# A change to a kernel

A Trainium2 kernel in raw Bass. Each change is traced through the code before it is run; then its result is given, and at the end why.

## The inputs

From the reference program:

~~~python
kernel_name = 'mk_gnn_ffn_d1_gnn_r8_b2c252'
~~~

The reference program's inputs, by name, type and shape:

~~~text
x: float32 [6250, 256]
src: int32 [200000]
dst: int32 [200000]
L0_gnn_W: float32 [256, 256]
L0_gnn_att_src: float32 [4, 64]
L0_gnn_att_dst: float32 [4, 64]
L0_gnn_bias: float32 [256]
L0_ffn_router_w1: float32 [256, 128]
L0_ffn_router_b1: float32 [128]
L0_ffn_router_w2: float32 [128, 6]
L0_ffn_router_b2: float32 [6]
L0_ffn_expert_w1: float32 [6, 256, 256]
L0_ffn_expert_b1: float32 [6, 256]
L0_ffn_expert_w2: float32 [6, 256, 256]
L0_ffn_expert_b2: float32 [6, 256]
L0_ffn_expert_w3: float32 [6, 256, 256]
L0_ffn_expert_b3: float32 [6, 256]
~~~

## The kernel

This version passes the check below. Parts that the changes do not touch are left out, as marked.

~~~python
from contextlib import ExitStack
import concourse.bass as bass
from concourse import mybir
N_NODES, DIM, N_EDGES = 6250, 256, 200000
HEADS, HEAD_DIM = 4, 64
EXPERTS, ROUTER_H = 6, 128
SLOPE, LN_EPS, SUM_EPS = 0.2, 1e-5, 1e-16
P = 128
NW = -(-N_NODES // P)
LAST_ROWS = N_NODES - (NW - 1) * P
TILES = 4
GE = TILES * P
NG = -(-N_EDGES // GE)
UNROLL = 6
STEPS = -(-(NG + NW - 1) // UNROLL) * UNROLL
CHUNKS = 4
assert STEPS <= CHUNKS * P and NG <= CHUNKS * P
HC = HEAD_DIM + 1
ROW = HEADS * HC
BIG = 1.0e30
CAP = 1.0e18
PAD_DST = 1 << 20
BW = 7
NB = NW // BW
BN = BW * P
HALF = BN // 2
def block_parts(has_next):
    order = []
    for e in range(EXPERTS):
        if has_next and e >= 2:
            order.append((("sum", "norm", "turn", "route")[e - 2], None))
        if has_next or e + 1 < EXPERTS:
            order.append(("h1", e + 1))
        order.append(("h2", e))
        if e:
            order.append(("out", e - 1))
    return order + [("out", EXPERTS - 1)]
def gnn_moe_program(nc, x, src, dst, gat_w, att_src, att_dst, gat_bias, r_w1, r_b1, r_w2, r_b2,
                    e_w1, e_b1, e_w2, e_b2, e_w3, e_b3, out):
    f32, i32, bf16 = mybir.dt.float32, mybir.dt.int32, mybir.dt.bfloat16
    ALU, ACT, AX = mybir.AluOpType, mybir.ActivationFunctionType, mybir.AxisListType
    src_pad = nc.dram_tensor("src_pad", [NG + 1, GE], i32, kind="Internal").ap()
    dst_pad = nc.dram_tensor("dst_pad", [NG + 1, GE], i32, kind="Internal").ap()
    node_rows = nc.dram_tensor("node_rows", [NW * P, ROW], f32, kind="Internal").ap()
    flag_rows = nc.dram_tensor("flag_rows", [CHUNKS * P, TILES, HEADS, P], f32, kind="Internal").ap()
    window_list = nc.dram_tensor("window_list", [CHUNKS * P], i32, kind="Internal").ap()
    with ExitStack() as ctx:
        def sb(name, cols, dt=f32, parts=P):
            return ctx.enter_context(nc.sbuf_tensor(name, [parts, cols], dt))
        def sem(name):
            return ctx.enter_context(nc.semaphore(name))
        def sems(name, n):
            return [sem(f"{name}{i}") for i in range(n)]
        acc = sb("acc", NW * ROW)
        state = sb("state", NW * 8)
        parts3 = sb("parts3", NW * 24, bf16)
        ident = sb("ident", P)
        ident_b = sb("ident_b", P, bf16)
        iota_b = sb("iota_b", P, bf16)
        waug = sb("waug", 2 * (ROW + HEADS))
        ew1, ew2, ew3 = (sb(f"ew{i}", EXPERTS * 2 * 256) for i in (1, 2, 3))
        eb1, eb2 = (sb(f"eb{i}", EXPERTS * 2) for i in (1, 2))
        eb3 = sb("eb3", EXPERTS * DIM)
        rw1, rb1, rw2, rb2 = sb("rw1", 2 * ROUTER_H), sb("rb1", 1), sb("rw2", EXPERTS), sb("rb2", EXPERTS)
        gbias = sb("gbias", DIM)
        eps = sb("eps", 1)
        arena = sb("arena", UNROLL * (TILES * ROW + 2 * TILES * P))
        rows_at, oh_at = 0, UNROLL * TILES * ROW
        ohb_at = oh_at + UNROLL * TILES * P
        oht_at = ohb_at + UNROLL * TILES * P // 2
        column_data = sb("column_data", 3 * CHUNKS * P * TILES)
        columns = column_data[:, :].rearrange("p (s c) -> p s c", c=3 * TILES)
        flag_ring = sb("flag_ring", UNROLL * P, parts=16)
        scan_ring = sb("scan_ring", UNROLL * P, parts=16)
        idx_ring = sb("idx_ring", UNROLL * TILES, i32)
        col_ring = sb("col_ring", UNROLL * 2 * TILES)
        seg_ring = sb("seg_ring", UNROLL * 16, bf16)
        part_ring = sb("part_ring", UNROLL * 24, bf16)
        top = sb("top", HEADS)
        top_e = sb("top_e", HEADS)
        top_l = sb("top_l", HEADS)
        fall = sb("fall", UNROLL * HEADS)
        keep = sb("keep", UNROLL * HEADS)
        zsum = sb("zsum", 16)
        zlr = sb("zlr", 16)
        zexp = sb("zexp", UNROLL * 16)
        wexp = sb("wexp", UNROLL * 16)
        windows = sb("windows", CHUNKS * P, i32, parts=1)
        def rows(u):
            return arena[:, rows_at + u * TILES * ROW:rows_at + (u + 1) * TILES * ROW]
        def onehot32(u):
            return arena[:, oh_at + u * TILES * P:oh_at + (u + 1) * TILES * P]
        def onehot(u):
            return arena[:, ohb_at + u * TILES * P // 2:ohb_at + (u + 1) * TILES * P // 2].bitcast(bf16)
        def onehot_t(u):
            return arena[:, oht_at + u * TILES * P // 2:oht_at + (u + 1) * TILES * P // 2].bitcast(bf16)
        dst_i = arena[:, 0:2048].bitcast(i32)
        src_i = arena[:, 2048:4096].bitcast(i32)
        rel_q = arena[:, 4096:6144]
        change = arena[:, 6144:8192 + 4]
        end_q = arena[:, 8200:10248]
        src_f = arena[:, 10248:12296]
        before = column_data[:, 0:2048]
        iota_step = column_data[:, 2048:2560]
        tri = column_data[:, 2560:2688]
        ones = column_data[:, 2688:2816]
        small = sb("small", 96)
        step_no = small[:, 0:4]
        width = small[:, 4:12].rearrange("p (c two) -> p c two", two=2)
        shifted = small[:, 12:16]
        cum = small[:, 16:20]
        found = small[:, 20:28]
        win_f = small[:, 28:32]
        neg_w = small[:, 32:36]
        prev_f = small[:, 36:44]
        ints = sb("ints", 40, i32)
        prev_first, prev_last = ints[:, 0:4], ints[:, 4:8]
        prev_first_w, prev_last_w = ints[:, 8:12], ints[:, 12:16]
        group_no, win_i, first_w = ints[:, 16:20], ints[:, 20:24], ints[:, 24:28]
        pads = sb("pads", 2 * GE, i32, parts=1)
        xn0 = [arena[:, 4096 + i * BW * DIM:4096 + (i + 1) * BW * DIM] for i in (0, 1)]
        xnt0 = arena[:, 7680:8192]
        attb, att_prod = arena[:, 8192:8704], arena[:, 8704:8960]
        least = sb("least", 24)
        ad_rest = sb("ad_rest", 2 * NW * HEADS)
        ynt = [arena[:, i * 2 * BN:(i + 1) * 2 * BN] for i in (0, 1)]
        h1t = [arena[:, (2 + i) * 2 * BN:(3 + i) * 2 * BN] for i in (0, 1)]
        h2t = [arena[:, (4 + i) * 2 * BN:(5 + i) * 2 * BN] for i in (0, 1)]
        xblk = [column_data[:, i * BW * DIM:(i + 1) * BW * DIM] for i in (0, 1)]
        y = [sb(f"y{i}", BW * DIM) for i in (0, 1)]
        yn = column_data[:, 2 * BW * DIM:3 * BW * DIM]
        rht = arena[:, 12 * BN:13 * BN]
        stats3 = sb("stats3", BW * 6)
        mv3 = [sb(f"mv3_{i}", BW * 2) for i in (0, 1)]
        std = [sb(f"std{i}", BW) for i in (0, 1)]
        rstd = [sb(f"rstd{i}", BW) for i in (0, 1)]
        rsum28 = sb("rsum28", BW * HEADS)
        gate = [sb(f"gate{i}", BW * EXPERTS) for i in (0, 1)]
        rt = sb("rt", 12 * BW * EXPERTS)
        rev = sb("rev", BW * EXPERTS)
        bank = [ctx.enter_context(nc.psum_tensor(f"bank{i}", [P, 512], f32)) for i in range(8)]
        gat_in, bounds_ready = sem("gat_in"), sem("bounds_ready")
        weights_in, xblk_in = sem("weights_in"), sems("xblk_in", 2)
        consts = sem("consts")
        const_step = sem("const_step")
        dve_link, act_prep = sem("dve_link"), sem("act_prep")
        pads_set = sem("pads_set")
        edges_copied, bounds_in = sem("edges_copied"), sem("bounds_in")
        cum_ps, before_set, found_ps, groups_set = sem("cum_ps"), sem("before_set"), sem("found_ps"), sem("groups_set")
        group_rows_in = sem("group_rows_in")
        sched_set, flags_out, windows_out, windows_in = sem("sched_set"), sem("flags_out"), sem("windows_out"), sem("windows_in")
        col_ps, col_copied = sem("col_ps"), sem("col_copied")
        x_in = sems("x_in", 2)
        p1_stats, p1_var, p1_std, p1_rstd, p1_xn = (sem(f"p1_{n}") for n in ("stats", "var", "std", "rstd", "xn"))
        p1_xt_ps, p1_xt, p1_h, p1_acc, p1_ad = (sem(f"p1_{n}") for n in ("xt_ps", "xt", "h", "acc", "ad"))
        least_turn, least_ps, least_row, least_all = sem("least_turn"), sem("least_ps"), sem("least_row"), sem("least_all")
        shifted_set, self_fall, self_weight = sem("shifted_set"), sem("self_fall"), sem("self_weight")
        node_rows_out, waug_set, init_set = sem("node_rows_out"), sem("waug_set"), sem("init_set")
        idx_ready = sem("idx_ready")
        rows_in = sems("rows_in", UNROLL)
        flags_in = sems("flags_in", UNROLL)
        (cols_set, onehot_set, onehot32_set, oht_ps, oht_set, score_ps, scanned, scan_ps, seg_set, px_ps, parts_set,
         top_set, tope_set, lr_set, newmax_set, fall_set, keep_set, max_stored, ex_ps, zsum_set, zlr_set,
         z_set, wexp_set, w_set, msg_set, agg_ps, scaled, added) = (
            sem(n) for n in ("cols_set onehot_set onehot32_set oht_ps oht_set score_ps scanned scan_ps seg_set px_ps "
                             "parts_set top_set tope_set lr_set newmax_set fall_set keep_set max_stored "
                             "ex_ps zsum_set zlr_set z_set wexp_set w_set msg_set agg_ps scaled added").split())
        p3_y, p3_stats, p3_var, p3_std, p3_rstd, p3_yn, p3_yt_ps, p3_yt, p3_rh_ps, p3_rh, p3_lg_ps = (
            sem(f"p3_{n}") for n in ("y", "stats", "var", "std", "rstd", "yn", "yt_ps", "yt", "rh_ps", "rh", "lg_ps"))
        p3_ex_in, p3_ex_out, p3_e2_in, p3_e2_out, p3_route = (
            sem(f"p3_{n}") for n in ("ex_in", "ex_out", "e2_in", "e2_out", "route"))
        h1_ps, h1_set, h2_ps, h2_set = sem("h1_ps"), sem("h1_set"), sem("h2_ps"), sem("h2_set")
        o_ps, o_used, b3_used = sem("o_ps"), sem("o_used"), sem("b3_used")
        block_done, out_sem = sem("block_done"), sem("out_sem")
        block = ctx.enter_context(nc.Block())
        N_BOUNDS = 8
        N_WEIGHTS = 4 + 3 * EXPERTS + 3 + 1
        @block.sync
        def _(sp):
            sp.wait_ge(pads_set, 2)
            flat_s = src_pad.rearrange("g e -> (g e)")
            flat_d = dst_pad.rearrange("g e -> (g e)")
            sp.dma_start(flat_d[GE:GE + N_EDGES], dst).then_inc(edges_copied, 16)
            sp.dma_start(flat_s[GE:GE + N_EDGES], src).then_inc(edges_copied, 16)
            tail = (NG + 1) * GE - GE - N_EDGES
# ... lines 186 to 189 left out
            def load_x(b, to, done):
                last = P if b < NB - 1 else LAST_ROWS
                sp.dma_start(to[:, 0:(BW - 1) * DIM].rearrange("p (t d) -> p t d", d=DIM),
                             x[b * BN:b * BN + (BW - 1) * P, :].rearrange("(t p) d -> p t d", p=P)).then_inc(done, 16)
                sp.dma_start(to[0:last, (BW - 1) * DIM:BW * DIM],
                             x[b * BN + (BW - 1) * P:b * BN + (BW - 1) * P + last, :]).then_inc(done, 16)
# ... lines 196 to 241 left out
            def load_flags(s, u):
                sp.dma_start(flag_ring[:, u * P:(u + 1) * P],
                             flag_rows[bass.ds(s, 1), :, :, :].rearrange("s j h e -> (s j h) e")).then_inc(flags_in[u], 16)
# ... lines 245 to 265 left out
        def _(pool):
            pool.memset(pads[0:1, 0:GE], 0).then_inc(pads_set, 1)
            pool.memset(pads[0:1, GE:2 * GE], PAD_DST).then_inc(pads_set, 1)
            pool.memset(ident[:, :], 0.0).then_inc(const_step, 1)
            pool.memset(ident_b[:, :], 0.0).then_inc(const_step, 1)
            pool.memset(tri, 1.0).then_inc(const_step, 1)
            pool.wait_ge(const_step, 3)
            for m in (ident, ident_b):
                pool.affine_select(out=m[:, :], in_=m[:, :], compare_op=ALU.not_equal, fill=1.0,
                                   base=0, pattern=[[-1, P]], channel_multiplier=1).then_inc(consts, 1)
            pool.affine_select(out=tri, in_=tri, compare_op=ALU.is_ge, fill=0.0,
                               base=0, pattern=[[1, P]], channel_multiplier=-1).then_inc(consts, 1)
            pool.iota(iota_b[:, :], [[1, P]], base=0, channel_multiplier=0,
                      allow_small_or_imprecise_dtypes=True).then_inc(consts, 1)
            pool.iota(iota_step, [[1, CHUNKS * P]], base=1, channel_multiplier=0,
                      allow_small_or_imprecise_dtypes=True).then_inc(consts, 1)
            pool.iota(step_no, [[P, CHUNKS]], base=1, channel_multiplier=1,
                      allow_small_or_imprecise_dtypes=True).then_inc(consts, 1)
            pool.iota(rev[:, :], [[0, BW], [-1, EXPERTS]], base=EXPERTS, channel_multiplier=0,
                      allow_small_or_imprecise_dtypes=True).then_inc(consts, 1)
            pool.memset(ones, 1.0).then_inc(consts, 1)
            pool.memset(eps[:, :], LN_EPS).then_inc(consts, 1)
# ... lines 288 to 293 left out
            def gather(u):
                for j in range(TILES):
                    pool.indirect_dma_start(rows(u)[:, j * ROW:(j + 1) * ROW], None, node_rows,
                                            bass.IndirectOffsetOnAxis(ap=idx_ring[:, u * TILES + j:u * TILES + j + 1], axis=0)
                                            ).then_inc(rows_in[u], 16)
# ... lines 299 to 301 left out
            with pool.Fori(1, STEPS // UNROLL) as it:
                for u in range(UNROLL):
                    pool.wait_ge(idx_ready, it * UNROLL + (u + 1))
                    pool.wait_ge(agg_ps, it * UNROLL + (u - UNROLL + 1))
                    pool.nop(nofuse=True)
                    gather(u)
        FIRST_IT, LAST_IT = 2, STEPS // UNROLL - 1
        def iterate(eng, body):
            for k in range(-1, FIRST_IT * UNROLL):
                body(k // UNROLL, k % UNROLL, lambda off: 0 <= k + off < STEPS)
            with eng.Fori(FIRST_IT, LAST_IT) as it:
                for u in range(UNROLL):
                    body(it, u, lambda off: True)
            for k in range(LAST_IT * UNROLL, STEPS + 2):
                body(k // UNROLL, k % UNROLL, lambda off: 0 <= k + off < STEPS)
        def iterate_blocks(eng, run):
            with eng.Fori(0, NB // 2) as it:
                for par in range(2):
                    run(it * 2 + par, par, True)
            run(NB - 1, (NB - 1) % 2, False)
        @block.scalar
        def _(act):
            act.wait_ge(consts, 9)
            def p1_std_of(b):
                act.wait_ge(p1_var, BW * (b + 1))
                act.activation(std[b % 2][:, :].unsqueeze(2), mv3[b % 2][:, :].rearrange("p (t two) -> p t two", two=2)[:, :, 1:2],
                               ACT.Sqrt, bias=eps[:, 0:1]).then_inc(p1_std, 1)
# ... lines 329 to 346 left out
            act.wait_ge(flags_out, 16 * CHUNKS * HEADS)
            act.wait_ge(windows_in, 16)
            def stage_columns(it, u):
                at = columns[:, bass.ds(it * UNROLL + u, 1), :]
                act.activation(idx_ring[:, u * TILES:(u + 1) * TILES], at[:, :, 2 * TILES:3 * TILES].rearrange("p s c -> p (s c)"),
                               ACT.Copy).then_inc(idx_ready, 1)
                act.activation(col_ring[:, u * 8:u * 8 + 8], at[:, :, 0:2 * TILES].rearrange("p s c -> p (s c)"),
                               ACT.Copy).then_inc(cols_set, 1)
            for u in range(2):
                stage_columns(0, u)
            seen = {}
            def window_of(it, u):
                return act.value_load(windows[0:1, bass.ds(it * UNROLL + u, 1)], min_val=0, max_val=NW - 1)
            def act_iter(it, u, on):
                k = it * UNROLL + u
                v = (u - 1) % UNROLL
                if on(-1):
                    act.wait_ge(fall_set, k)
                    act.activation(keep[:, v * HEADS:(v + 1) * HEADS], fall[:, v * HEADS:(v + 1) * HEADS], ACT.Exp).then_inc(keep_set, 1)
                if on(-2):
                    u2 = (u - 2) % UNROLL
                    w = seen[u2] if u >= 3 else window_of(it + (u - 2) // UNROLL, u2)
                    act.wait_ge(keep_set, k - 1)
                    if on(-3):
                        act.wait_ge(added, k - 2)
                    act.nop(nofuse=True)
                    for h in range(HEADS):
                        part = acc[:, bass.ds(w * ROW + h * HC, HC)]
                        last = act.activation(part, part, ACT.Copy, scale=keep[:, u2 * HEADS + h:u2 * HEADS + h + 1])
                    last.then_inc(scaled, 1)
                if on(3):
                    it3, u3 = it + (u + 3) // UNROLL, (u + 3) % UNROLL
                    if not isinstance(it3, int) or it3 > 0:
                        act.wait_ge(rows_in[u3], it3 * (16 * TILES))
                        act.nop(nofuse=True)
                    stage_columns(it3, u3)
                if on(-1):
                    act.wait_ge(z_set, k)
                    act.activation(wexp[:, v * 16:v * 16 + 16], zexp[:, v * 16:v * 16 + 16], ACT.Exp).then_inc(wexp_set, 1)
                if on(1):
                    n = (u + 1) % UNROLL
                    act.wait_ge(onehot_set, k + 2)
                    act.activation(onehot32(n), onehot(n), ACT.Copy).then_inc(onehot32_set, 1)
                    act.wait_ge(oht_ps, k + 2)
                    act.activation(onehot_t(n), bank[n % 2][:, :].bitcast(bf16)[:, 0:TILES * P], ACT.Copy).then_inc(oht_set, 1)
                    w = seen[n] = window_of(it + (u + 1) // UNROLL, n)
                    act.activation(part_ring[:, n * 24:(n + 1) * 24], parts3[:, bass.ds(w * 24, 24)], ACT.Copy).then_inc(parts_set, 1)
            iterate(act, act_iter)
            act.wait_ge(weights_in, 16 * N_WEIGHTS)
            act.wait_ge(added, STEPS)
            def front_act(b, par, piece):
                if piece == "norm":
                    act.wait_ge(p3_var, (b + 1) * BW)
                    act.activation(std[par][:, :].unsqueeze(2), mv3[par][:, :].rearrange("p (t two) -> p t two", two=2)[:, :, 1:2],
                                   ACT.Sqrt, bias=eps[:, 0:1]).then_inc(p3_std, 1)
                elif piece == "turn":
                    for g in range(4):
                        nt = 2 if g < 3 else 1
                        act.wait_ge(p3_yt_ps, b * 4 + (g + 1))
                        act.activation(ynt[par][:, :].rearrange("p (k n) -> p k n", k=2)[:, :, 2 * g * P:(2 * g + nt) * P]
                                       .rearrange("p k (t n) -> p t k n", t=nt),
                                       bank[6 + g % 2][:, 0:nt * DIM].rearrange("p (t k n) -> p t k n", t=nt, k=2),
                                       ACT.Copy).then_inc(p3_yt, 1)
                    for half in range(2):
                        act.wait_ge(p3_rh_ps, b * 2 + (half + 1))
                        act.activation(rht[:, half * HALF:(half + 1) * HALF], bank[6 + half][:, 0:HALF], ACT.Relu,
                                       bias=rb1[:, 0:1]).then_inc(p3_rh, 1)
                elif piece == "route":
                    act.wait_ge(p3_ex_in, b + 1)
                    act.activation(rt[:, 42:84], rt[:, 0:42], ACT.Exp).then_inc(p3_ex_out, 1)
                    act.wait_ge(p3_e2_in, b + 1)
                    act.activation(rt[:, 7 * 42 + 7:7 * 42 + 14], rt[:, 7 * 42:7 * 42 + 7], ACT.Exp).then_inc(p3_e2_out, 1)
            def hidden_act(s, par, e, layer):
                to, bias, ready, done = ((h1t[par], eb1, h1_ps, h1_set), (h2t[par], eb2, h2_ps, h2_set))[layer]
                for m in range(2):
                    for half in range(2):
                        i = 2 * m + half
                        act.wait_ge(ready, s * 4 + (i + 1))
                        act.activation(to[:, m * BN + half * HALF:m * BN + (half + 1) * HALF], bank[i][:, 0:HALF],
                                       ACT.Relu, bias=bias[:, 2 * e + m:2 * e + m + 1]).then_inc(done, 1)
            for piece in ("norm", "turn", "route"):
                front_act(0, 0, piece)
            act.activation(eps[:, 0:1], eps[:, 0:1], ACT.Copy).then_inc(h2_set, 4)
            hidden_act(0, 0, 0, 0)
            def act_block(b, par, has_next):
                for kind, e in block_parts(has_next):
                    if kind in ("sum", "norm", "turn", "route"):
                        front_act(b + 1, 1 - par, kind)
                    elif kind == "h1":
                        hidden_act(b * EXPERTS + e, e % 2, e % EXPERTS, 0)
                    elif kind == "h2":
                        hidden_act(b * EXPERTS + e, e % 2, e, 1)
            iterate_blocks(act, act_block)
        @block.tensor
        def _(pe):
            pe.wait_ge(consts, 9)
            def p1_turn(t):
                pe.wait_ge(p1_xn, t + 1)
                if t >= 2:
                    pe.wait_ge(p1_xt, t - 1)
                b, i = t // BW, t % BW
                for kk in range(2):
                    last = pe.transpose(bank[t % 2][:, kk * P:(kk + 1) * P], xn0[b % 2][:, i * DIM + kk * P:i * DIM + (kk + 1) * P], ident[:, :])
                last.then_inc(p1_xt_ps, 1)
            def p1_project(t):
                s = t % 2
                pe.wait_ge(p1_xt, t + 1)
                if t >= 2:
                    pe.wait_ge(p1_ad, t - 1)
                for kk in range(2):
                    last = pe.matmul(bank[2 + s][:, 0:ROW + HEADS], xnt0[:, s * DIM + kk * P:s * DIM + (kk + 1) * P],
                                     waug[:, kk * (ROW + HEADS):(kk + 1) * (ROW + HEADS)], start=(kk == 0), stop=(kk == 1))
                last.then_inc(p1_h, 1)
            p1_turn(0)
            pe.wait_ge(waug_set, 1)
            for t in range(NW):
                if t + 1 < NW:
                    p1_turn(t + 1)
                p1_project(t)
                if t == 0:
                    pe.wait_ge(before_set, 1)
                    pe.matmul(bank[6][:, 0:CHUNKS], tri, width[:, :, 1:2].rearrange("p c o -> p (c o)"), start=True, stop=False)
                    pe.matmul(bank[6][:, 0:CHUNKS], ones, shifted, start=False, stop=True).then_inc(cum_ps, 1)
                    pe.wait_ge(before_set, 2)
                    for q in range(CHUNKS):
                        for c in range(CHUNKS):
                            last = pe.matmul(bank[7][:, 2 * q:2 * q + 2], before[:, c * 512 + q * P:c * 512 + (q + 1) * P],
                                             width[:, c, :], start=(c == 0), stop=(c == CHUNKS - 1))
                    last.then_inc(found_ps, 1)
            pe.wait_ge(least_turn, 1)
            pe.transpose(bank[6][0:HEADS, 0:P], least[:, 0:HEADS], ident[:, :]).then_inc(least_ps, 1)
            pe.wait_ge(least_row, 1)
            pe.matmul(bank[7][:, 0:HEADS], ones[0:HEADS, :], least[0:HEADS, 8:12], start=True, stop=True).then_inc(least_all, 1)
            pe.wait_ge(sched_set, 1)
            n = 0
            for q in range(CHUNKS):
                for of in (rel_q, end_q, src_f):
                    if n >= 2:
                        pe.wait_ge(col_copied, n - 1)
                    for j in range(TILES):
                        last = pe.transpose(bank[4 + n % 2][:, j * P:(j + 1) * P], of[:, q * GE + j * P:q * GE + (j + 1) * P], ident[:, :])
                    last.then_inc(col_ps, 1)
                    n += 1
            def pe_iter(it, u, on):
                k = it * UNROLL + u
                v = (u - 1) % UNROLL
                def sum_rows(tiles):
                    for j in tiles:
                        last = pe.matmul(bank[6 + v % 2][:, 0:ROW], onehot32(v)[:, j * P:(j + 1) * P],
                                         rows(v)[:, j * ROW:(j + 1) * ROW], start=(j == 0), stop=(j == TILES - 1))
                    return last
                if on(0):
                    pe.wait_ge(scanned, k + 1)
                    pe.nop(nofuse=True)
                    pe.transpose(bank[3][:, 0:16], scan_ring[:, u * P:(u + 1) * P], ident[0:16, 0:16]).then_inc(scan_ps, 1)
                if on(1):
                    n = (u + 1) % UNROLL
                    pe.wait_ge(onehot_set, k + 2)
                    if on(-1):
                        pe.wait_ge(oht_set, k)
                    for j in range(TILES):
                        last = pe.transpose(bank[n % 2][:, :].bitcast(bf16)[:, j * P:(j + 1) * P], onehot(n)[:, j * P:(j + 1) * P], ident_b[:, :])
                    last.then_inc(oht_ps, 1)
                if on(0):
                    pe.wait_ge(seg_set, k + 1)
                    for j in range(TILES):
                        last = pe.matmul(bank[4][:, j * 4:j * 4 + 4], onehot(u)[:, j * P:(j + 1) * P],
                                         seg_ring[:, u * 16 + j * 4:u * 16 + j * 4 + 4], start=True, stop=True)
                    last.then_inc(px_ps, 1)
                if on(-1):
                    pe.wait_ge(onehot32_set, k)
                    pe.wait_ge(msg_set, k)
                    sum_rows(range(0, TILES // 2))
                if on(0):
                    pe.wait_ge(oht_set, k + 1)
                    pe.wait_ge(newmax_set, k + 1)
                    for j in range(TILES):
                        for part in range(3):
                            last = pe.matmul(bank[5][:, j * 8:j * 8 + 8], onehot_t(u)[:, j * P:(j + 1) * P],
                                             part_ring[:, u * 24 + part * 8:u * 24 + part * 8 + 8],
                                             start=(part == 0), stop=(part == 2))
                    last.then_inc(ex_ps, 1)
                if on(1):
                    n = (u + 1) % UNROLL
                    pe.wait_ge(rows_in[n], (it + (u + 1) // UNROLL + 1) * (16 * TILES))
                    scores = rows(n).rearrange("p (r c) -> p r c", c=HC)[:, :, HEAD_DIM:HC].rearrange("p r o -> p (r o)")
                    pe.transpose(bank[2][0:16, 0:P], scores, ident[:, :]).then_inc(score_ps, 1)
                if on(-1):
                    sum_rows(range(TILES // 2, TILES)).then_inc(agg_ps, 1)
            iterate(pe, pe_iter)
            pe.wait_ge(weights_in, 16 * N_WEIGHTS)
            def front_pe(b, par, piece):
                if piece != "turn":
                    return
                pe.wait_ge(p3_yn, b + 1)
                for g in range(4):
                    nt = 2 if g < 3 else 1
                    if g >= 2:
                        pe.wait_ge(p3_yt, b * 4 + (g - 1))
                    for i in range(nt):
                        t = 2 * g + i
                        for kk in range(2):
                            last = pe.transpose(bank[6 + g % 2][:, (2 * i + kk) * P:(2 * i + kk + 1) * P],
                                                yn[:, t * DIM + kk * P:t * DIM + (kk + 1) * P], ident[:, :])
                    last.then_inc(p3_yt_ps, 1)
                pe.wait_ge(p3_yt, b * 4 + 4)
                for half in range(2):
                    for kk in range(2):
                        last = pe.matmul(bank[6 + half][:, 0:HALF], rw1[:, kk * ROUTER_H:(kk + 1) * ROUTER_H],
                                         ynt[par][:, kk * BN + half * HALF:kk * BN + (half + 1) * HALF],
                                         start=(kk == 0), stop=(kk == 1))
                    last.then_inc(p3_rh_ps, 1)
                pe.wait_ge(p3_rh, b * 2 + 2)
                for t in range(BW):
                    last = pe.matmul(bank[6][:, t * EXPERTS:(t + 1) * EXPERTS], rht[:, t * P:(t + 1) * P], rw2[:, :],
                                     start=True, stop=True)
                last.then_inc(p3_lg_ps, 1)
            def hidden_pe(s, par, e, ypar, layer, before):
                frm = ynt[ypar] if layer == 0 else h1t[par]
                w, done = ((ew1, h1_ps), (ew2, h2_ps))[layer]
                if layer == 1:
                    pe.wait_ge(h1_set, s * 4 + 4)
                for m in range(2):
                    for half in range(2):
                        i = 2 * m + half
                        if before == "h2 of s-2":
                            pe.wait_ge(h2_set, s * 4 + (i - 3))
                        elif before == "h1 of s+1":
                            pe.wait_ge(h1_set, s * 4 + (i + 5))
                        elif before == "h2 of s-1":
                            pe.wait_ge(h2_set, s * 4 + (i + 1))
                        for kk in range(2):
                            last = pe.matmul(bank[i][:, 0:HALF], w[:, e * 512 + kk * 256 + m * P:e * 512 + kk * 256 + (m + 1) * P],
                                             frm[:, kk * BN + half * HALF:kk * BN + (half + 1) * HALF],
                                             start=(kk == 0), stop=(kk == 1))
                        last.then_inc(done, 1)
            def out_pe(s, par, e):
                pe.wait_ge(h2_set, s * 4 + 8)
                for t in range(BW):
                    pe.wait_ge(o_used, s * BW + (t + 1))
                    for kk in range(2):
                        last = pe.matmul(bank[4 + (e + t) % 2][:, 0:DIM], h2t[par][:, kk * BN + t * P:kk * BN + (t + 1) * P],
                                         ew3[:, e * 512 + kk * 256:e * 512 + (kk + 1) * 256], start=(kk == 0), stop=(kk == 1))
                    last.then_inc(o_ps, 1)
            front_pe(0, 0, "turn")
            hidden_pe(0, 0, 0, 0, 0, None)
            pe.wait_ge(h1_set, 4)
            def pe_block(b, par, has_next):
                for kind, e in block_parts(has_next):
                    if kind in ("sum", "norm", "turn", "route"):
                        front_pe(b + 1, 1 - par, kind)
                    elif kind == "h1":
                        hidden_pe(b * EXPERTS + e, e % 2, e % EXPERTS, par if e < EXPERTS else 1 - par, 0, "h2 of s-2")
                    elif kind == "h2":
                        hidden_pe(b * EXPERTS + e, e % 2, e, par, 1,
                                  "h1 of s+1" if has_next or e + 1 < EXPERTS else "h2 of s-1")
                    else:
                        out_pe(b * EXPERTS + e, e % 2, e)
            iterate_blocks(pe, pe_block)
        @block.vector
        def _(dve):
            links = [0]
            def link(ins):
                links[0] += 1
                ins.then_inc(dve_link, 1)
                dve.wait_ge(dve_link, links[0])
            def p1_norm(b):
                xb, mv, n0 = y[b % 2], mv3[b % 2], b * BW
                dve.wait_ge(x_in[b % 2], 32 * (b // 2 + 1))
                if b >= 2:
                    dve.wait_ge(p1_h, n0 - BW)
                for i in range(BW):
                    dve.bn_stats(stats3[:, i * 6:(i + 1) * 6], xb[:, i * DIM:(i + 1) * DIM]).then_inc(p1_stats, 1)
                for i in range(BW):
                    dve.wait_ge(p1_stats, n0 + i + 1)
                    dve.bn_aggr(mv[:, 2 * i:2 * i + 2], stats3[:, i * 6:(i + 1) * 6]).then_inc(p1_var, 1)
            def p1_apply(b):
                xb, mv, n0 = y[b % 2], mv3[b % 2], b * BW
                dve.wait_ge(p1_std, b + 1)
                dve.reciprocal(rstd[b % 2][:, :], std[b % 2][:, :]).then_inc(p1_rstd, 1)
                dve.wait_ge(p1_rstd, b + 1)
                for i in range(BW):
                    dve.tensor_scalar(xn0[b % 2][:, i * DIM:(i + 1) * DIM], xb[:, i * DIM:(i + 1) * DIM],
                                      mv[:, 2 * i:2 * i + 1], rstd[b % 2][:, i:i + 1], ALU.subtract, ALU.mult).then_inc(p1_xn, 1)
            def p1_take(t):
                s = t % 2
                dve.wait_ge(p1_h, t + 1)
                dve.tensor_copy(acc[:, t * ROW:(t + 1) * ROW], bank[2 + s][:, 0:ROW]).then_inc(p1_acc, 1)
                dve.tensor_copy(state[:, t * 8 + 4:t * 8 + 8], bank[2 + s][:, ROW:ROW + HEADS]).then_inc(p1_ad, 1)
            link(dve.memset(ints[:, 3:4], 0))
            link(dve.memset(ints[:, 7:8], P * 1000))
            dve.memset(small[:, 60:61], 0.0).then_inc(bounds_ready, 1)
            p1_norm(0)
            dve.wait_ge(gat_in, 16 * 5)
            for kk in range(2):
                o = kk * (ROW + HEADS)
                feats = waug[:, o:o + ROW].rearrange("p (h c) -> p h c", c=HC)
                for which in range(2):
                    link(dve.tensor_tensor(att_prod.rearrange("p (h c) -> p h c", h=HEADS), feats[:, :, 0:HEAD_DIM],
                                           attb[:, which * DIM:(which + 1) * DIM].rearrange("p (h c) -> p h c", h=HEADS), ALU.mult))
                    to = feats[:, :, HEAD_DIM:HC] if which == 0 else waug[:, o + ROW:o + ROW + HEADS].unsqueeze(2)
                    link(dve.tensor_reduce(to, att_prod.rearrange("p (h c) -> p h c", h=HEADS), AX.X, ALU.add))
            dve.memset(small[:, 59:60], 0.0).then_inc(waug_set, 1)
            p1_apply(0)
            dve.wait_ge(consts, 9)
            dve.wait_ge(bounds_in, 16 * N_BOUNDS)
            link(dve.tensor_single_scalar(ints[:, 8:16], ints[:, 0:8], 7, ALU.arith_shift_right))
            link(dve.tensor_copy(prev_f, ints[:, 8:16]))
            link(dve.memset(width, 1.0))
            link(dve.scalar_tensor_tensor(width[:, :, 1:2].rearrange("p c o -> p (c o)"), prev_f[:, 4:8], 1.0, prev_f[:, 0:4], ALU.add, ALU.subtract))
            link(dve.memset(shifted, 0.0))
            for c in range(1, CHUNKS):
                link(dve.tensor_tensor(shifted[:, c:c + 1], shifted[:, c - 1:c], width[:, c - 1, 1:2], ALU.add))
            dve.memset(small[:, 61:62], 0.0).then_inc(before_set, 1)
            dve.wait_ge(cum_ps, 1)
            link(dve.tensor_copy(cum, bank[6][:, 0:CHUNKS]))
            for c in range(CHUNKS):
                link(dve.tensor_scalar(before[:, c * 512:(c + 1) * 512], iota_step, cum[:, c:c + 1], None, ALU.is_ge))
            dve.memset(small[:, 61:62], 0.0).then_inc(before_set, 1)
            dve.wait_ge(found_ps, 1)
            link(dve.tensor_copy(found, bank[7][:, 0:2 * CHUNKS]))
            counts = found.rearrange("p (q two) -> p q two", two=2)
            dve.tensor_copy(group_no, counts[:, :, 0:1].rearrange("p q o -> p (q o)")).then_inc(groups_set, 1)
            for b in range(NB):
                if b + 1 < NB:
                    p1_norm(b + 1)
                for i in range(BW):
                    p1_take(b * BW + i)
                    if i == 1 and b + 1 < NB:
                        p1_apply(b + 1)
            acc_all = acc[:, :].rearrange("p (t h c) -> p t h c", h=HEADS, c=HC)
            score_all = acc_all[:, :, :, HEAD_DIM:HC].rearrange("p t h o -> p t (h o)")
            st_all = state[:, :].rearrange("p (t c) -> p t c", c=8)
            dve.wait_ge(p1_acc, NW)
            dve.wait_ge(p1_ad, NW)
            dve.tensor_reduce(least[:, 0:HEADS].unsqueeze(2), score_all.rearrange("p t h -> p h t"), AX.X, ALU.min).then_inc(least_turn, 1)
            dve.wait_ge(least_ps, 1)
            link(dve.tensor_reduce(least[0:HEADS, 4:5], bank[6][0:HEADS, 0:P], AX.X, ALU.min))
            dve.tensor_scalar(least[0:HEADS, 8:12], ident[0:HEADS, 0:HEADS], least[0:HEADS, 4:5], None, ALU.mult).then_inc(least_row, 1)
            dve.wait_ge(least_all, 1)
            link(dve.tensor_copy(least[:, 12:16], bank[7][:, 0:HEADS]))
# ... lines 688 to 735 left out
            def window_of(it, u):
                return dve.value_load(windows[0:1, bass.ds(it * UNROLL + u, 1)], min_val=0, max_val=NW - 1)
            def dve_iter(it, u, on):
                k = it * UNROLL + u
                v = (u - 1) % UNROLL
                scores = rows(v).rearrange("p (j h c) -> p j h c", h=HEADS, c=HC)[:, :, :, HEAD_DIM:HC].rearrange("p j h o -> p j (h o)")
                ex = bank[5][:, 0:32].rearrange("p (j c) -> p j c", c=8)
                def one_hot(tiles):
                    n = (u + 1) % UNROLL
                    for j in tiles:
                        last = dve.tensor_scalar(onehot(n)[:, j * P:(j + 1) * P], iota_b[:, :], col_ring[:, n * 8 + j:n * 8 + j + 1],
                                                 None, ALU.is_equal)
                    return last
                if on(0):
                    dve.wait_ge(flags_in[u], (it + 1) * 16)
                    dve.wait_ge(score_ps, k + 1)
                    dve.tensor_tensor_scan(scan_ring[:, u * P:(u + 1) * P], flag_ring[:, u * P:(u + 1) * P],
                                           bank[2][0:16, 0:P], -BIG, ALU.add, ALU.max).then_inc(scanned, 1)
                if on(-1):
                    dve.wait_ge(ex_ps, k)
                    dve.tensor_tensor(zsum[:, :].rearrange("p (j h) -> p j h", h=HEADS), scores, ex[:, :, 0:4], ALU.add).then_inc(zsum_set, 1)
                if on(1):
                    dve.wait_ge(cols_set, k + 2)
                    one_hot((0, 1))
                if on(-1):
                    dve.wait_ge(zsum_set, k)
                    dve.scalar_tensor_tensor(zlr[:, :], zsum[:, :], SLOPE, zsum[:, :], ALU.mult, ALU.max).then_inc(zlr_set, 1)
                if on(1):
                    one_hot((2,))
                if on(-1):
                    dve.wait_ge(zlr_set, k)
                    dve.tensor_tensor(zexp[:, v * 16:v * 16 + 16].rearrange("p (j h) -> p j h", h=HEADS),
                                      zlr[:, :].rearrange("p (j h) -> p j h", h=HEADS), ex[:, :, 4:8], ALU.subtract).then_inc(z_set, 1)
                if on(1):
                    one_hot((3,)).then_inc(onehot_set, 1)
                if on(0):
                    dve.wait_ge(scan_ps, k + 1)
                    dve.tensor_tensor(seg_ring[:, u * 16:u * 16 + 16].rearrange("p (j h) -> p j h", h=HEADS),
                                      bank[3][:, 0:16].rearrange("p (j h) -> p j h", h=HEADS),
                                      col_ring[:, u * 8 + 4:u * 8 + 8].unsqueeze(2).to_broadcast([P, TILES, HEADS]),
                                      ALU.mult).then_inc(seg_set, 1)
                if on(-1):
                    dve.wait_ge(wexp_set, k)
                    parts = rows(v).rearrange("p (r c) -> p r c", c=HC)
                    weight = wexp[:, v * 16:v * 16 + 16].unsqueeze(2)
                    dve.tensor_single_scalar(parts[:, :, HEAD_DIM:HC], weight, CAP, ALU.min).then_inc(w_set, 1)
                    dve.scalar_tensor_tensor(parts[:, :, 0:HEAD_DIM], weight.to_broadcast([P, 16, HEAD_DIM]), CAP,
                                             parts[:, :, 0:HEAD_DIM], ALU.min, ALU.mult).then_inc(msg_set, 1)
                if on(0):
                    w = wreg[u] = window_of(it, u)
                    new = part_ring[:, u * 24 + 4:u * 24 + 8]
# ... lines 787 to 792 left out
                    dve.wait_ge(parts_set, k + 1)
                    if on(-1):
                        dve.wait_ge(max_stored, k)
                    dve.wait_ge(lr_set, k + 1)
                    dve.tensor_tensor(new, top_l[:, :], state[:, bass.ds(w * 8, 4)], ALU.max).then_inc(newmax_set, 1)
                if on(-2):
                    u2 = (u - 2) % UNROLL
                    w2 = window_of(it + (u - 2) // UNROLL, u2) if u < 2 else wreg[u2]
                    here = acc[:, bass.ds(w2 * ROW, ROW)]
                    dve.wait_ge(scaled, k - 1)
                    dve.wait_ge(agg_ps, k - 1)
                    dve.tensor_tensor(here, here, bank[6 + u2 % 2][:, 0:ROW], ALU.add).then_inc(added, 1)
                if on(0):
                    dve.wait_ge(newmax_set, k + 1)
                    dve.tensor_tensor(fall[:, u * HEADS:(u + 1) * HEADS], state[:, bass.ds(w * 8, 4)], new, ALU.subtract).then_inc(fall_set, 1)
                    dve.wait_ge(fall_set, k + 1)
                    dve.nop(nofuse=True)
                    dve.tensor_copy(state[:, bass.ds(w * 8, 4)], new).then_inc(max_stored, 1)
            iterate(dve, dve_iter)
            dve.wait_ge(weights_in, 16 * N_WEIGHTS)
            dve.wait_ge(added, STEPS)
            class Serial:
                per_block, n, base = 0, 0, 0
            def begin(b):
                Serial.n, Serial.base = 0, b * Serial.per_block
            def plink(ins):
                Serial.n += 1
                ins.then_inc(p3_y, 1)
                dve.wait_ge(p3_y, Serial.base + Serial.n)
            T = [rt[:, i * 42:(i + 1) * 42] for i in range(12)]
            C = [T[i].rearrange("p (t e) -> p t e", e=EXPERTS) for i in range(12)]
            REV = rev[:, :].rearrange("p (t e) -> p t e", e=EXPERTS)
            def one(i):
                return rt[:, 10 * 42 + i * 7:10 * 42 + (i + 1) * 7].unsqueeze(2)
            def wide(i):
                return one(i).to_broadcast([P, BW, EXPERTS])
            def front_dve(b, par, piece):
# ... lines 830 to 841 left out
                elif piece == "norm":
                    for t in range(BW):
                        dve.bn_stats(stats3[:, t * 6:(t + 1) * 6], yb[:, t * DIM:(t + 1) * DIM]).then_inc(p3_stats, 1)
                    for t in range(BW):
                        dve.wait_ge(p3_stats, b * BW + (t + 1))
                        dve.nop(nofuse=True)
                        dve.bn_aggr(mv[:, 2 * t:2 * t + 2], stats3[:, t * 6:(t + 1) * 6]).then_inc(p3_var, 1)
                    dve.wait_ge(p3_std, b + 1)
# ... lines 850 to 902 left out
            def dve_block(b, par, has_next):
                for kind, e in block_parts(has_next):
                    if kind in ("sum", "norm", "turn", "route"):
                        front_dve(b + 1, 1 - par, kind)
                    elif kind == "out":
                        out_dve(b * EXPERTS + e, par, e)
            iterate_blocks(dve, dve_block)
_INS = ["x", "src", "dst", "L0_gnn_W", "L0_gnn_att_src", "L0_gnn_att_dst", "L0_gnn_bias", "L0_ffn_router_w1",
        "L0_ffn_router_b1", "L0_ffn_router_w2", "L0_ffn_router_b2", "L0_ffn_expert_w1", "L0_ffn_expert_b1",
        "L0_ffn_expert_w2", "L0_ffn_expert_b2", "L0_ffn_expert_w3", "L0_ffn_expert_b3"]
def kernel(**inputs):
# ... lines 914 to 919 left out
    for name in _INS:
        a = _np.ascontiguousarray(inputs[name])
        arrays[f"in_{name}"] = a
        args.append(nc.dram_tensor(f"in_{name}", a.shape, _mybir.dt.from_np(a.dtype), kind="ExternalInput").ap())
    args.append(nc.dram_tensor("out_dram", (N_NODES, DIM), _mybir.dt.float32, kind="ExternalOutput").ap())
# ... lines 925 to 928 left out
~~~

## The check

Each version is built for the chip and then run in the instruction-level simulator with its race detector on. The run must end, and the outputs must be finite and agree with the reference within bounds. A version can fail by a data race, a semaphore race, a deadlock, NaN or inf, wrong values, a read of memory that it has not written, or a refusal by the build. The simulator fills memory that was never written with NaN and refuses most reads of bytes that still belong to an earlier tile. The race detector takes semaphore waits and drains, with what follows from them, as order. Queue order serves between TensorE's matmuls and transposes, except in the row-tile case below; on another engine it does not order a compute instruction's write after an earlier compute instruction's read, whatever the distance. It also counts as data races, when nothing orders them, two engines on one PSUM bank and 32-partition quadrant, reads included; two matmuls from different row tiles of one tiling mode into one bank and quadrant; and two Pool instructions in which different Q7 cores both read or both write the same 16 partitions, the cores being counted from each operand's start partition. A wait on an engine's compute instruction covers its earlier compute instructions. Most reads of SBUF or PSUM bytes last written under another tensor's name are refused, padding included.

## Change 1, to the kernel above

~~~diff
--- before.py
+++ after.py
@@ -12,6 +12,7 @@
 GE = TILES * P
 NG = -(-N_EDGES // GE)
 UNROLL = 6
+FILL = 4
 STEPS = -(-(NG + NW - 1) // UNROLL) * UNROLL
 CHUNKS = 4
 assert STEPS <= CHUNKS * P and NG <= CHUNKS * P
@@ -514,6 +515,8 @@
                                          seg_ring[:, u * 16 + j * 4:u * 16 + j * 4 + 4], start=True, stop=True)
                     last.then_inc(px_ps, 1)
                 if on(-1):
+                    for _ in range(FILL):
+                        pe.matmul(bank[6 + v % 2][:, 0:512], ident_b[:, :], onehot(u)[:, 0:512], start=True, stop=True)
                     pe.wait_ge(onehot32_set, k)
                     pe.wait_ge(msg_set, k)
                     sum_rows(range(0, TILES // 2))
~~~

### Trace

1. Hunk one adds `FILL = 4`, a Python constant. Hunk two, in `pe_iter` under `on(-1)`, issues four matmuls before `pe.wait_ge(onehot32_set, k)` and `pe.wait_ge(msg_set, k)`. Each reads `ident_b` and `onehot(u)[:, 0:512]` and writes `bank[6 + v % 2][:, 0:512]` with start and stop set. No semaphore is incremented.

2. Legality. `ident_b` is bf16 [128, 128]; `onehot(u)` is TILES*P = 512 bf16 columns. The output is 512 fp32 columns on 128 partitions, 2 KiB. The Trainium skill's PSUM page allows one bank per matmul output, so the size fits exactly. Both inputs lie in SBUF. This closes legality.

3. Do the fillers spoil the accumulation? The first `sum_rows` matmul has `start=(j == 0)`, which clears the bank's bits over the written quadrants and overwrites columns 0:260. Both halves of `sum_rows` follow the four fillers, so no filler falls inside that group. Columns 260:512 keep filler values, but `added` reads only `0:ROW`, with ROW = 260. Values are unaffected if the bank is free.

4. Is `onehot(u)` written? At k = 1, slot 1 was written by DVE in trip 0, and PE waited `onehot_set` >= 2 in its own trip 0. In general trip k-1 waits `onehot_set` >= k+1. STEPS: NG = 391, NW = 49, 439 rounds up to 444. At k = 444, u = 0 and slot 0 holds group 438, written and waited for long before. Its next DVE rewrite would be group 444, which does not exist. In the steady loop slot u is rewritten five trips later, behind `ex_ps` waits that cover the fillers. This read closes.

5. Who last read the target bank? Trip k targets group k-1's bank. The same-parity predecessor is group k-3, read by `dve.tensor_tensor(here, here, bank[6 + u2 % 2][:, 0:ROW], ALU.add)` in DVE trip k-1. Originally `msg_set` >= k covered that read, since the message of DVE trip k follows it. The fillers now stand ahead of that wait, so another wait must cover the read.

6. First trips. At k = 1 (bank 6) and k = 2 (bank 7) the earlier users are the phase-one reads of `cum`, `found` and `least`. PE's `scanned` waits follow those on DVE, so they are covered.

7. Middle trip, k = 100: group 99, bank 7; predecessor group 97, added in DVE trip 99. PE trip 100 first executes `pe.wait_ge(scanned, k + 1)`, value 101. That scan opens DVE trip 100, after the add. `seg_set` >= 101 is later still. The fillers are ordered, and the DVE add of trip 100 itself uses group 98's bank 6.

8. Last trips. The tail runs k = 438 to 445. At k = 443 `on(0)` still holds and the same waits apply. At k = 444, `on(0)` and `on(1)` are false and `on(-1)` is true: `scanned`, `seg_set`, `oht_set` and `newmax_set` waits are all skipped. The fillers are the first PE instructions of the trip. Here v = 5, so they write bank 7; the predecessor is group 441, also bank 7, added in DVE trip 443.

9. Do PE trip 443's waits cover that add? They are `scanned` 444, `seg_set` 444, `onehot32_set` 443, `msg_set` 443, `oht_set` 444 and `newmax_set` 444. The latest on DVE is `newmax_set`, and in the printed `dve_iter` it stands before the `on(-2)` block holding the add. `oht_set` 444 comes from ACT trip 442, before the add. Afterwards PE only runs the second `sum_rows` half into bank 6. No wait reaches the add of group 441.

10. From the other side, that DVE add waits `scaled` >= 442 and `agg_ps` >= 442. Neither orders it after or before the fillers of trip 444. So PE writes and DVE reads bank 7, all quadrants and overlapping columns, unordered. The PSUM page states that such a pair is not arbitrated. The partly left-out lines in `dve_iter` precede `newmax_set` and cannot supply a PE wait.

11. Other faults: no increment changed, so no semaphore race or deadlock arises. An overwritten partial sum would also give wrong values, but this depends on timing, while the missing order holds on every schedule. The forecast is a data race on bank 7 at the drain trip k = 444.

Verdict before the run: it fails with a data race (chance of passing: 6 in 100).

### Result

The version failed with a data race.

~~~text
PsumBankConflict: PSUM bank conflict (core 0): PE WRITE(bank7) and the earlier DVE READ(bank7) both use PSUM bank 7, partitions 0-31, and nothing orders them: the earlier instruction is DVE instruction #8301 and engine PE is only synchronized with DVE instructions through #8300.
Prior Instruction I-7894 : DVE TensorTensor out=[dt.float32@acc_set:R[DVE_tmp_7899][[12740, 128], [1, 260]]] in=[dt.float32@acc_set:R[DVE_tmp_7899][[12740, 128], [1, 260]], dt.float32@bank7_set:[[512, 128], [1, 260]]] op=AluOpType.add  update:S[added]++1
Current Instruction I-4337 :  PE Matmult out=[dt.float32@bank7_set:[[512, 128], [1, 512]]] in=[dt.bfloat16@arena_set+18624:[[24768, 128], [1, 512]], dt.bfloat16@ident_b_set:[[128, 128], [1, 128]]] start_tensor_calc=True stop_tensor_calc=True tile_size=(128, 128) tile_position=(0, 0) 
~~~

## Trying a fix

Steps 8 to 10 found this fault: the PE WRITE(bank7) is a filler of trip 444, the DVE READ(bank7), #8301, is the `added` add of trip 443, and #8300, as far as PE is synchronized, fits `newmax_set`. The repair must make PE wait for that add before the fillers.

~~~diff
--- before.py
+++ after.py
@@ -516,4 +516,6 @@
                     last.then_inc(px_ps, 1)
                 if on(-1):
+                    if on(-3):
+                        pe.wait_ge(added, k - 2)
                     for _ in range(FILL):
                         pe.matmul(bank[6 + v % 2][:, 0:512], ident_b[:, :], onehot(u)[:, 0:512], start=True, stop=True)
~~~

DVE trip k-1 raises `added` to k-2 with the add of group k-3, the bank's last reader; at k = 444 that is 442. That add needs `agg_ps` only to k-2, from PE trip k-2, and `scan_ps` to k, signalled before the fillers, so no cycle appears. Later increments of `added` follow through ACT's `added` wait and `scaled`. Trips 1 and 2 have no predecessor and keep their `scanned` cover. The remaining risk lies in left-out lines. Chance of passing: 93 in 100.

The patched version passed the check.

The run confirms that the `added` wait closes the race and builds no deadlock; the patched version was not run on a chip. It cures the fault and keeps all four fillers. They give up only running beside the add of group 441, since in trips 3 to 443 the `scanned` wait already puts the fillers after their bank's previous add. The forecast's "Trips 1 and 2 have no predecessor" holds only for groups: phase one used both banks. No other place needs mending.

## Why change 1 failed

The deciding rule is the check's: two engines on one PSUM bank and 32-partition quadrant need an order, reads included. In the passing kernel, `pe.wait_ge(msg_set, k)` stood before every write that `pe_iter` makes to banks 6 and 7 in trip k and gave that order, because the message of DVE trip k follows the add of trip k-1.

The Trainium skill's PSUM page says that the chip does not arbitrate: an overlap raises PSUM_COLLISION. A filler that runs before the add, with `start=True`, would replace the sum of group 441. So the fault can show on a chip too (not run).

The trace in hindsight. Steps 8 to 10 decided it, and their finding holds: the tail trip loses the `scanned` wait, and `newmax_set` stops just short of the add.

Step 9 is false in "Afterwards PE only runs the second `sum_rows` half into bank 6": after the `newmax_set` wait, twelve `ex` matmuls into bank 5 come first, then two into bank 6. The finding stands, since none of them waits on the add.

Step 11's possible wrong values come from the same missing order; the patched version supplies it through `added`.

To carry over. When PSUM writes are added ahead of an existing wait in a software-pipelined loop, recheck the bank's previous use by another engine, read or write, in every trip, and above all in the drain trips, where guarded waits such as `scanned` are no longer issued.
